# A change to a kernel

A Trainium2 kernel in raw Bass. Each change is traced through the code before it is run; then its result is given, and at the end why.

## The inputs

From the reference program:

~~~python
kernel_name = 'mk_prb_d1_jaxref_r4_14a4fa'
~~~

The reference program's inputs, by name, type and shape:

~~~text
L0_attn_x: float32 [1, 4096, 256]
L0_attn_in_proj_w: float32 [1024, 256]
L0_attn_conv_w: float32 [512, 1, 4]
L0_attn_conv_b: float32 [512]
L0_attn_x_proj_w: float32 [544, 512]
L0_attn_dt_proj_w: float32 [512, 512]
L0_attn_dt_proj_b: float32 [512]
L0_attn_A_log: float32 [512, 16]
L0_attn_D: float32 [512]
L0_attn_out_proj_w: float32 [256, 512]
L0_ffn_gate_w: float32 [256, 8]
L0_ffn_w1: float32 [8, 256, 1024]
L0_ffn_w2: float32 [8, 1024, 256]
~~~

## The kernel

This version passes the check below. Parts that the changes do not touch are left out, as marked.

~~~python
from contextlib import ExitStack
import numpy as np
import concourse.bass as bass
from concourse import mybir
ALU = mybir.AluOpType
ACT = mybir.ActivationFunctionType
F32 = mybir.dt.float32
F32R = mybir.dt.float32r
I32 = mybir.dt.int32
AX_X = mybir.AxisListType.X
P = 128
L = 4096
D = 256
KD = D // P
DI = 512
CT = DI // P
S = 16
TAPS = 4
T = 256
NCH = L // T
TT = T // P
NT = L // P
SQ = 4
NQ = S // SQ
STEPS = CT * NQ
E = 8
F = 1024
FT = F // P
HF = F // 2
SLOTS = 72
GROUPS = NCH // 2
GS = 2 * STEPS
GM = SLOTS // (GROUPS - 2)
BLOCK_AT = [m * GS // GM for m in range(GM - 1)] + [GS - 4]
FOLD_FROM = GS - 4
AHEAD = 2
EPS = 1e-5
SP_CUT = 30.0
PJ_X, PJ_OUT, PJ_Z, PJ_DT, PJ_BC, PJ_SPREAD = 8, 10, 11, 13, 15, 16
PJ_HEAD = 15
def pj_index(J, r):
    if isinstance(J, int) and J == 0 and r < PJ_OUT:
        return PJ_HEAD + r
    if isinstance(J, int) and J >= NCH - 1 and r == PJ_OUT:
        return PJ_HEAD - 1 + 24 * (NCH - 1) + PJ_X + J - (NCH - 1)
    return PJ_HEAD - 1 + 24 * J + r
def pj_ahead(J, r):
    if isinstance(J, int) and J == 0:
        return {PJ_X: 0, PJ_X + 1: 1, PJ_Z: 2, PJ_Z + 1: 3, PJ_DT: 4, PJ_DT + 1: 5, PJ_BC: 6}.get(r, r - PJ_SPREAD + 7)
    return pj_index(J - 1, r)
def spread_use(J, q, i):
    if q < 2:
        return pj_ahead(J, PJ_SPREAD + 4 * q + i)
    return pj_index(J, 4 * (q - 2) + i)
def wait(eng, sem, value):
    if isinstance(value, int) and value <= 0:
        return
    eng.wait_ge(sem, value)
def mamba_moe_kernel(nc, x, in_wT, conv_w, conv_b, xp_w, bc_wT, dt_wT, dt_b, A_log, D_skip, out_wT,
                     gate_w, w1, w2, out):
    with ExitStack() as ctx:
        def sb(name, shape, dt=F32):
            return ctx.enter_context(nc.sbuf_tensor(name, shape, dt))
        def sem(name):
            return ctx.enter_context(nc.semaphore(name))
        xnT_d = nc.dram_tensor("xnT_d", [NCH, P, KD * T], F32, kind="Internal").ap()
        rows_d = nc.dram_tensor("rows_d", [(SLOTS + 8) * P, D], F32, kind="Internal").ap()
        yrows_d = nc.dram_tensor("yrows_d", [SLOTS * P, D], F32, kind="Internal").ap()
        mix_d = nc.dram_tensor("mix_d", [L, D], F32, kind="Internal").ap()
        w2s = sb("w2s", [P, E * FT * D])
        w1s = sb("w1s", [P, 3, KD, HF])
        w_in = sb("w_in", [P, KD, 2 * DI])
        w_dt = sb("w_dt", [P, CT, DI])
        w_bc = sb("w_bc", [P, CT, P])
        w_out = sb("w_out", [P, CT, D])
        ident = sb("ident", [P, P])
        pick = sb("pick", [P, 2 * S], F32R)
        a_neg = sb("a_neg", [P, CT, S])
# ... lines 79 to 81 left out
        dskip = sb("dskip", [P, CT])
        gw = sb("gw", [P, KD, E])
        bc = sb("bc", [P, 2, S, T])
        xnT = sb("xnT", [P, KD, T])
        xres = sb("xres", [P, TT, D])
        xraw = sb("xraw", [P, CT, TAPS - 1 + T])
# ... lines 88 to 95 left out
        bcr = sb("bcr", [P, T], F32R)
        xs = sb("xs", [P, 3, D])
        xsT = sb("xsT", [P, KD, P])
        hT = sb("hT", [P, FT, P])
        pos = sb("pos", [P, 2, NT], I32)
        wgt = sb("wgt", [P, 2, NT])
        slot_e = sb("slot_e", [P, SLOTS + AHEAD], I32)
        xc = dx
        xnT_all = w2s[:, 0:L * KD].rearrange("p (j k t) -> p j k t", k=KD, t=T)
        xn_all = w2s[:, L * KD:].rearrange("p (n d) -> p n d", d=D)
        xw_tmp = delta.rearrange("p a c t -> p (a c t)").rearrange("p (c j) -> p c j", c=CT)
        dtw_tmp = dx.rearrange("p a c t -> p (a c t)").rearrange("p (c j) -> p c j", c=CT)
        w1s_flat = w1s.rearrange("p r k f -> p (r k f)")
        hT_flat = hT.rearrange("p f n -> p (f n)")
        zeros = w1s_flat[:, 0:8 * D]
        stats = w1s_flat[:, 8 * D:8 * D + 6 * NT].rearrange("p (n k) -> p n k", k=6)
# ... lines 112 to 124 left out
        hs = ctx.enter_context(nc.psum_tensor("hs", [P, 2, SQ * T], F32))
        ysum = ctx.enter_context(nc.psum_tensor("ysum", [P, 512], F32))
        pj = ctx.enter_context(nc.psum_tensor("pj", [P, 512], F32))
        m0 = ctx.enter_context(nc.psum_tensor("m0", [P, 512], F32))
        m1 = ctx.enter_context(nc.psum_tensor("m1", [P, 512], F32))
        def hs_bank(J):
            return hs[:, J // 2 % 2, 512 * (J % 2):512 * (J % 2) + 512]
# ... lines 132 to 154 left out
        ys_out = [sem(f"ys_out{i}") for i in range(3)]
        xsT_full, xsT_ready, h_full, h_act, y_full, y_ready = (
            sem("xsT_full"), sem("xsT_ready"), sem("h_full"), sem("h_act"), sem("y_full"), sem("y_ready"))
        pick_in = [sem(f"pick_in{i}") for i in range(4)]
        mix_in = [sem(f"mix_in{i}") for i in range(4)]
        fin_half, fin_ready = sem("fin_half"), sem("fin_ready")
        fin_out = [sem(f"fin_out{i}") for i in range(4)]
        x_t = x.rearrange("(n p) d -> p n d", p=P)
        mix_t = mix_d.rearrange("(n p) d -> p n d", p=P)
        out_t = out.rearrange("(n p) d -> p n d", p=P)
        rows_t = rows_d.rearrange("(n p) d -> n p d", p=P)
        yrows_t = yrows_d.rearrange("(n p) d -> n p d", p=P)
        N_W = 12
        N_CONST = 6
        block = ctx.enter_context(nc.Block())
        @block.sync
        def _(sp):
            for i in range(8):
                nc.sync.dma_start(xn_all[:, 4 * i:4 * i + 4, :], x_t[:, 4 * i:4 * i + 4, :]).then_inc(x_load[i], 16)
            sp.wait_ge(w_load, 16 * N_W)
            for J in range(NCH):
                sp.wait_ge(head_Tcopy, J + 1)
                nc.sync.dma_start(xnT_d[J], xnT_all[:, J].rearrange("p k t -> p (k t)")).then_inc(head_Tstore, 16)
            sp.wait_ge(zero_ready, 1)
            zview = rows_d.rearrange("(b p r) d -> b p (r d)", p=P, r=8)
            for b in range(SLOTS // 8 + 1):
                nc.sync.dma_start(zview[b], zeros).then_inc(zero_stored, 16)
            sp.wait_ge(head_Tstore, 16 * NCH)
            def load_xnT(J):
                nc.sync.dma_start(xnT[:].rearrange("p k t -> p (k t)"),
                                  xnT_d[bass.ds(J, 1), :, :].rearrange("o p n -> (o p) n")).then_inc(xnT_in, 16)
            def expert_of(slot):
                return sp.value_load(slot_e[0:1, bass.ds(slot, 1)], min_val=0, max_val=E - 1)
            def load_w1(e, hf, ring):
                nc.sync.dma_start(w1s[:, ring].rearrange("p k f -> p (k f)"),
                                  w1[bass.ds(2 * e + hf, 1), :, :].rearrange("o p n -> (o p) n")).then_inc(w1_in[ring], 16)
            def load_rows(slot, ring):
                nc.sync.dma_start(xs[:, ring, :], rows_t[bass.ds(slot, 1), :, :].rearrange("o p d -> (o p) d")
                                  ).then_inc(xs_in[ring], 16)
            def load_w2(e):
                nc.sync.dma_start(w2s[:, e * FT * D:(e + 1) * FT * D], w2[e]).then_inc(w2_load, 16)
            def load_mix(n):
                b = n % 4
                sp.wait_ge(mix_out, 16 * (n // TT + 1))
                if n == 0:
                    for r in range(3):
                        sp.wait_ge(w1_in[r], 16 * (2 * SLOTS // 3 + 1))
                    sp.wait_ge(h_full, 2 * SLOTS + 2)
                wait(sp, fin_out[b], 16 * (n // 4))
                nc.sync.dma_start(fin[:, 3 * b, :], mix_t[:, n, :]).then_inc(mix_in[b], 16)
            def store_out(n):
                sp.wait_ge(fin_ready, n + 1)
                nc.sync.dma_start(out_t[:, n, :], fin[:, 3 * (n % 4), :]).then_inc(fin_out[n % 4], 16)
            load_xnT(1)
            sp.wait_ge(gate_done, NT)
            for e in range(E // 2):
                load_w2(e)
            def body(g, first=False, last=False):
                blocks = not (first or last)
                for kk in range(GS):
                    ci, k = kk // STEPS, kk % STEPS
                    J = 2 * g + ci
                    if k == 8 and not last:
                        sp.wait_ge(pj_full, pj_index(J, PJ_Z + 1) + 1)
                        load_xnT(J + 2)
                    if k == 7:
                        if not (first and ci == 0):
                            sp.wait_ge(pj_free, pj_index(J, PJ_OUT) + 1)
                            nc.sync.dma_start(mix_t[:, bass.ds(TT * (J - 1), TT), :], xres[:]).then_inc(mix_out, 16)
                    if k == 10:
                        wait(sp, mix_out, 16 * J)
                        nc.sync.dma_start(xres[:], x_t[:, bass.ds(TT * J, TT), :]).then_inc(xres_in, 16)
                    if blocks:
                        for m in range(GM):
                            block_io(g, kk, m)
                    if last:
                        if kk >= 4:
                            store_out(kk - 4)
                        if kk < NT - TT:
                            load_mix(kk)
            def block_io(g, kk, m):
                slot = GM * (g - 1) + m
                if kk == BLOCK_AT[m] + 1:
                    e, e_next = expert_of(slot + 1), expert_of(slot + 2)
                    sp.wait_ge(h_full, 2 * slot + 3)
                    load_w1(e, 1, (2 * m + 3) % 3)
                    sp.wait_ge(h_full, 2 * slot + 4)
                    load_w1(e_next, 0, (2 * m + 4) % 3)
                    sp.wait_ge(ys_out[(m + 2) % 3], 16 * (4 * (g - 1) + (m + 2) // 3 + 1))
                    load_rows(slot + 2, (m + 2) % 3)
                if kk == BLOCK_AT[m] + 3:
                    sp.wait_ge(y_ready, slot + 2)
                    nc.sync.dma_start(yrows_t[bass.ds(slot, 1), :, :].rearrange("o p d -> (o p) d"),
                                      xs[:, m % 3, :]).then_inc(ys_out[m % 3], 16)
            body(0, first=True)
            sp.wait_ge(route_ready, 1)
            e = expert_of(0)
            load_w1(e, 0, 0)
            load_w1(e, 1, 1)
            load_w1(expert_of(1), 0, 2)
            sp.wait_ge(scattered, 16 * 2 * NT)
            load_rows(0, 0)
            load_rows(1, 1)
            for r in range(3):
                sp.sem_inc(ys_out[r], 16)
            for e in range(E // 2, E):
                load_w2(e)
            with sp.Fori(1, GROUPS - 1) as g:
                body(g)
            body(GROUPS - 1, last=True)
            sp.wait_ge(pj_free, pj_index(NCH, PJ_OUT) + 1)
            nc.sync.dma_start(mix_t[:, TT * (NCH - 1):TT * NCH, :], xres[:]).then_inc(mix_out, 16)
            for n in range(NT - TT, NT):
                load_mix(n)
            for n in range(NT - 4, NT):
                store_out(n)
            for b in range(4):
                sp.wait_ge(fin_out[b], 16 * NT // 4)
            for r in range(AHEAD):
                sp.wait_ge(xs_in[r], 16 * (SLOTS // 3 + 1))
        @block.gpsimd
        def _(pool):
            nc.gpsimd.memset(zeros, 0.0).then_inc(zero_ready, 1)
            nc.gpsimd.memset(ident[:], 0.0)
            nc.gpsimd.memset(half[:, 0, 0:2 * P], 0.0)
            nc.gpsimd.memset(pickf, 0.0).then_inc(const_ready, 1)
            pool.wait_ge(const_ready, 1)
            nc.gpsimd.affine_select(out=ident[:], in_=ident[:], compare_op=ALU.not_equal, fill=1.0, base=0,
                                    pattern=[[-1, P]], channel_multiplier=1)
            nc.gpsimd.affine_select(out=upper, in_=upper, compare_op=ALU.is_ge, fill=1.0, base=0,
                                    pattern=[[-1, P]], channel_multiplier=1)
            nc.gpsimd.memset(ones, 1.0).then_inc(const_ready, 1)
            nc.gpsimd.affine_select(out=pickf, in_=pickf, compare_op=ALU.not_equal, fill=1.0, base=0,
                                    pattern=[[-1, 2 * S]], channel_multiplier=1).then_inc(const_ready, 1)
            pool.wait_ge(const_ready, 3)
            nc.gpsimd.affine_select(out=pickf, in_=pickf, compare_op=ALU.not_equal, fill=1.0, base=-2 * S,
                                    pattern=[[-1, 2 * S]], channel_multiplier=1).then_inc(const_ready, 1)
            nc.gpsimd.iota(em8i, pattern=[[1, E]], base=-E, channel_multiplier=0).then_inc(const_ready, 1)
            nc.gpsimd.iota(sloti, pattern=[[1, SLOTS]], base=0, channel_multiplier=0).then_inc(const_ready, 1)
            def scatter(n, c):
                nc.gpsimd.indirect_dma_start(
                    out=rows_d, out_offset=bass.IndirectOffsetOnAxis(ap=pos[:, c, n:n + 1], axis=0),
                    in_=xn_all[:, n, :], in_offset=None).then_inc(scattered, 16)
            def gather(n):
                b = n % 4
                wait(pool, fin_ready, n - 3)
                for c in range(2):
                    nc.gpsimd.indirect_dma_start(
                        out=fin[:, 3 * b + 1 + c, :], out_offset=None, in_=yrows_d,
                        in_offset=bass.IndirectOffsetOnAxis(ap=pos[:, c, n:n + 1], axis=0)).then_inc(pick_in[b], 16)
            def make_u(g, kk):
                ci, k = kk // STEPS, kk % STEPS
                J, c, q = 2 * g + ci, k // NQ, k % NQ
                K = GS * g + kk
                if k == 0:
                    pool.wait_ge(dx_ready, J + 1)
                if c == 0:
                    pool.wait_ge(pj_free, spread_use(J, q, 1) + 1)
                wait(pool, scan_done, K - 1)
                nc.gpsimd.tensor_tensor(
                    u[:, kk % 2, :].rearrange("p (s t) -> p s t", s=SQ),
                    dx[:, ci, c, :].unsqueeze(1).broadcast_to([P, SQ, T]),
                    bc[:, 0, SQ * q:SQ * q + SQ, :], ALU.mult).then_inc(u_done, 1)
            def halve(g, kk):
                K = GS * g + kk
                pool.wait_ge(mul_done, K + 1)
                if not (isinstance(K, int) and K < GS):
                    pool.wait_ge(sum_done, K - 3)
                nc.gpsimd.tensor_tensor(half[:, kk % 4, :], prod[:, kk % 2, 0:SQ * T // 2],
                                        prod[:, kk % 2, SQ * T // 2:SQ * T], ALU.add).then_inc(half_done, 1)
            def gate(g, ci, c):
                J = 2 * g + ci
                pool.wait_ge(y_skip, CT * J + c + 1)
                nc.gpsimd.tensor_tensor(gz[:, ci % 2, c, :], xin[:, ci % 2, c, :], gz[:, ci % 2, c, :],
                                        ALU.mult).then_inc(gated, 1)
            def body(g, first=False, last=False):
                for kk in range(GS):
                    if not (last and kk == GS - 1):
                        make_u(g if kk < GS - 1 else g + 1, (kk + 1) % GS)
                    if kk == 0 and not first:
                        halve(g - 1, GS - 1)
                    if kk > 0 and not last and not (first and kk - 1 < FOLD_FROM):
                        halve(g, kk - 1)
                    if (first or last) and kk % 4 == 1 and not (first and kk == 1):
                        gate(g, (kk - 5) // STEPS, (kk // 4 - 1) % CT)
                    if not (first or last) and kk % 4 == 3:
                        gate(g, (kk - 7) // STEPS, (kk // 4 - 1) % CT)
                    if first and kk >= 4:
                        if kk == 4:
                            pool.wait_ge(route_ready, 1)
                            pool.wait_ge(zero_stored, 16 * (SLOTS // 8 + 1))
                        for i in range(3 * (kk - 4), min(3 * (kk - 3), 2 * NT)):
                            scatter(i // 2, i % 2)
                    if last and kk == 1:
                        for r in range(3):
                            pool.wait_ge(ys_out[r], 16 * (SLOTS // 3 + 1))
                            pool.wait_ge(w1_in[r], 16 * (2 * SLOTS // 3 + 1))
                    if last and kk >= 1:
                        gather(kk - 1)
# ... lines 354 to 361 left out
        def _(act):
            def load(dst, src, s=w_load):
                nc.scalar.dma_start(dst, src).then_inc(s, 16)
# ... lines 365 to 379 left out
            def copy_T(J):
                act.wait_ge(head_T, J + 1)
                nc.scalar.activation(xnT_all[:, J].rearrange("p k t -> p (k t)"), hs_bank(J), ACT.Copy
                                     ).then_inc(head_Tcopy, 1)
            def copy_wm(jt):
                act.wait_ge(wm_full, jt + 1)
                nc.scalar.activation(w_dt[:, jt, :], (m0, m1)[jt % 2][:], ACT.Copy).then_inc(wm_free, 1)
            def copy_x(J, pair):
                act.wait_ge(pj_full, pj_ahead(J, PJ_X + pair) + 1)
                if pair == 0:
                    act.wait_ge(halo_ready, J + 1)
                nc.scalar.activation(xraw[:, 2 * pair:2 * pair + 2, TAPS - 1:],
                                     pj[:].rearrange("p (c t) -> p c t", c=2), ACT.Copy).then_inc(pj_free, 1)
            def silus(J, ci):
                for pair in range(2):
                    act.wait_ge(pj_full, pj_ahead(J, PJ_Z + pair) + 1)
                    nc.scalar.activation(gz[:, ci, 2 * pair:2 * pair + 2, :],
                                         pj[:].rearrange("p (c t) -> p c t", c=2), ACT.Silu).then_inc(pj_free, 1)
                for c in range(CT):
                    act.wait_ge(conv_done, CT * J + c + 1)
                    nc.scalar.activation(xin[:, ci, c, :], xc[:, ci, c, :], ACT.Silu,
                                         bias=cb[:, c:c + 1]).then_inc(xin_ready, 1)
                nc.scalar.preload_act_table_set("natural_log_exp_and_others")
            def softplus(J, par):
                act.wait_ge(sp_min, J + 1)
                nc.scalar.activation(xc[:, par], xc[:, par], ACT.Exp).then_inc(sp_exp, 1)
                act.wait_ge(sp_exp, J + 1)
                nc.scalar.activation(xc[:, par], xc[:, par], ACT.Ln, bias=1.0).then_inc(sp_ln, 1)
            def spread_copy(J, q, first=False):
                for i in range(4):
                    act.wait_ge(pj_full, spread_use(J, q, i) + 1)
                    if i == 0 and not first:
                        act.wait_ge(u_done, STEPS * (J - 1) + STEPS - NQ + q + 1)
                        act.wait_ge(mul_done, STEPS * (J - 1) + STEPS - NQ + q + 1)
                    s0 = SQ * q + 2 * (i % 2)
                    nc.scalar.activation(bc[:, i // 2, s0:s0 + 2, :].rearrange("p s t -> p (s t)"),
                                         pj[:], ACT.Copy).then_inc(pj_free, 1)
            def decay(g, kk):
                ci, k = kk // STEPS, kk % STEPS
                J, c, q = 2 * g + ci, k // NQ, k % NQ
                if k == 0:
                    act.wait_ge(delta_ready, J + 1)
                wait(act, mul_done, GS * g + kk - 1)
                for s in range(SQ):
                    ins = nc.scalar.activation(hs[:, kk % 2, s * T:(s + 1) * T], delta[:, ci, c, :], ACT.Exp,
                                               scale=a_neg[:, c, SQ * q + s:SQ * q + s + 1])
                ins.then_inc(exp_done, 1)
# ... lines 427 to 445 left out
            def body(g, first=False, last=False):
                for kk in range(GS):
                    ci, k = kk // STEPS, kk % STEPS
                    J = 2 * g + ci
                    if not (last and kk == GS - 1):
                        decay(g if kk < GS - 1 else g + 1, (kk + 1) % GS)
                    if first and kk == 2:
                        act.wait_ge(gap_ready, 1)
                        nc.scalar.activation(small[3], small[3], ACT.Exp).then_inc(gap_exp, 1)
                    prep = not (last and ci == 1)
                    if k < 2:
                        spread_copy(J, 2 + k, first and ci == 0)
                    if prep:
                        if k == 2 or k == 3:
                            copy_x(J + 1, k - 2)
                        if k == 7:
                            silus(J + 1, 1 - ci)
                        if k == 11:
                            softplus(J + 1, 1 - ci)
                        if k >= 14:
                            spread_copy(J + 1, k - 14)
                    for m in range(GM):
                        if not (first or last) and kk == BLOCK_AT[m] + 1:
                            slot = GM * (g - 1) + m
                            act.wait_ge(y_full, slot + 1)
                            for hf in range(2):
                                act.wait_ge(h_full, 2 * slot + hf + 3)
                                nc.scalar.activation(
                                    hT[:, 4 * hf:4 * hf + 4, :].rearrange("p f n -> p (f n)"),
                                    (m1, m0)[hf][:], ACT.Gelu_apprx_tanh).then_inc(h_act, 1)
                            nc.scalar.preload_act_table_set("natural_log_exp_and_others")
            act.sem_inc(h_act, 2)
            body(0, first=True)
            with act.Fori(1, GROUPS - 1) as g:
# ... lines 480 to 482 left out
        def _(dve):
# ... lines 484 to 497 left out
            def then(ins):
                count[0] += 1
                ins.then_inc(rt, 1)
                dve.wait_ge(rt, count[0])
# ... lines 502 to 509 left out
            with dve.Fori(0, NT // 4) as i:
                for j in range(4):
                    row = xn_all[:, bass.ds(4 * i + j, 1), :].rearrange("p o d -> p (o d)")
                    nc.vector.tensor_scalar(row, row, mv[:, bass.ds(4 * i + j, 1), 0:1].rearrange("p o k -> p (o k)"),
                                            rstd[:, bass.ds(4 * i + j, 1)], ALU.subtract, ALU.mult
                                            ).then_inc(xn_ready, 1)
            def v(i):
                return w1s_flat[:, D * i:D * i + NT * E].rearrange("p (n e) -> p n e", e=E)
            lg = m1[:, 0:NT * E].rearrange("p (n e) -> p n e", e=E)
            shape = [P, NT, E]
            em8_b = em8.unsqueeze(1).broadcast_to(shape)
            def over_e(a):
                return a.unsqueeze(2).broadcast_to(shape)
# ... lines 523 to 539 left out
            def place():
# ... lines 541 to 544 left out
                dve.wait_ge(prefix_ready, 1)
                below = m0[:, 0:256].rearrange("p (n e) -> p n e", e=E)
                total = m0[:, 256:512].rearrange("p (n e) -> p n e", e=E)
                for e in range(E):
                    ins = nc.vector.tensor_tensor_scan(v(6)[:, :, e], ones[:, 0:NT], total[:, :, e], 0.0, ALU.mult, ALU.add)
# ... lines 550 to 587 left out
            def copy_delta(J, ci, pair):
                dve.wait_ge(pj_full, pj_ahead(J, PJ_DT + pair) + 1)
                for j in range(2):
                    c = 2 * pair + j
                    ins = nc.vector.tensor_scalar(delta[:, ci, c, :], pj[:, T * j:T * j + T], dtb[:, c:c + 1], None,
                                                  ALU.add)
                ins.then_inc(pj_free, 1)
            def cut(J, ci):
                dve.wait_ge(pj_free, pj_ahead(J, PJ_DT + 1) + 1)
                nc.vector.tensor_scalar(xc[:, ci], delta[:, ci], SP_CUT, None, ALU.min).then_inc(sp_min, 1)
            def split_bc(J):
                dve.wait_ge(pj_full, pj_ahead(J, PJ_BC) + 1)
                nc.vector.tensor_copy(bcr[:], pj[:, 0:T]).then_inc(bcr_round, 1)
                dve.wait_ge(bcr_round, J + 1)
                ins = nc.vector.tensor_tensor(bcr[2 * S:4 * S, :], pj[2 * S:4 * S, 0:T],
                                              bcr[2 * S:4 * S, :].bitcast(F32), ALU.subtract)
                ins.then_inc(pj_free, 1)
            def finish_delta(J, ci):
                dve.wait_ge(sp_ln, J + 1)
                nc.vector.tensor_tensor(delta[:, ci], delta[:, ci], xc[:, ci], ALU.max).then_inc(delta_ready, 1)
                dve.wait_ge(delta_ready, J + 1)
                nc.vector.tensor_tensor(dx[:, ci], delta[:, ci], xin[:, ci], ALU.mult).then_inc(dx_ready, 1)
            def skip_term(g, ci, c):
                J = 2 * g + ci
                dve.wait_ge(sum_done, STEPS * J + NQ * c + NQ)
                nc.vector.scalar_tensor_tensor(out=xin[:, ci % 2, c, :], in0=xin[:, ci % 2, c, :], scalar=dskip[:, c:c + 1],
                                               in1=ysum[:, 0:T], op0=ALU.mult, op1=ALU.add).then_inc(y_skip, 1)
            def add_experts(n):
                b = n % 4
                acc = fin[:, 3 * b, :]
                dve.wait_ge(mix_in[b], 16 * (n // 4 + 1))
                dve.wait_ge(pick_in[b], 32 * (n // 4 + 1))
                nc.vector.scalar_tensor_tensor(out=acc, in0=fin[:, 3 * b + 1, :], scalar=wgt[:, 0, n:n + 1], in1=acc,
                                               op0=ALU.mult, op1=ALU.add).then_inc(fin_half, 1)
                dve.wait_ge(fin_half, n + 1)
                nc.vector.scalar_tensor_tensor(out=acc, in0=fin[:, 3 * b + 2, :], scalar=wgt[:, 1, n:n + 1], in1=acc,
                                               op0=ALU.mult, op1=ALU.add).then_inc(fin_ready, 1)
            def add_x(J):
                dve.wait_ge(pj_full, pj_index(J + 1, PJ_OUT) + 1)
                dve.wait_ge(xres_in, 16 * (J + 1))
                ins = nc.vector.tensor_tensor(xres[:].rearrange("p n d -> p (n d)"), pj[:],
                                              xres[:].rearrange("p n d -> p (n d)"), ALU.add)
                ins.then_inc(pj_free, 1)
            conv(0, 0, 0, True)
            conv(0, 0, 1)
            dve.wait_ge(a_exp, 1)
            nc.vector.tensor_scalar(a_neg[:], a_neg[:], -1.0, None, ALU.mult).then_inc(a_ready, 1)
            copy_delta(0, 0, 0)
            copy_delta(0, 0, 1)
            cut(0, 0)
            split_bc(0)
            finish_delta(0, 0)
            def body(g, first=False, last=False):
                blocks = not (first or last)
                for kk in range(GS):
                    ci, k = kk // STEPS, kk % STEPS
                    J, c, q = 2 * g + ci, k // NQ, k % NQ
                    K = GS * g + kk
                    prep = not (last and ci == 1)
                    dve.wait_ge(exp_done, K + 1)
                    dve.wait_ge(u_done, K + 1)
                    at_zero = first and ci == 0
                    if not at_zero:
                        dve.wait_ge(carry_saved, K - STEPS + 1)
                    for s in range(SQ):
                        h = hs[:, kk % 2, s * T:(s + 1) * T]
                        start = 0.0 if at_zero else carry[:, c, SQ * q + s:SQ * q + s + 1]
                        ins = nc.vector.tensor_tensor_scan(h, h, u[:, kk % 2, s * T:(s + 1) * T], start, ALU.mult, ALU.add)
                    ins.then_inc(scan_done, 1)
                    if (first or last) and kk % 4 == 1 and not (first and kk == 1):
                        skip_term(g, (kk - 5) // STEPS, (kk // 4 - 1) % CT)
                    if not (first or last) and kk % 4 == 3:
                        skip_term(g, (kk - 7) // STEPS, (kk // 4 - 1) % CT)
                    if first and kk == 1:
                        choose()
                    if first and kk == 2:
                        place()
                    if k == 5 and not at_zero:
                        add_x(J - 1)
                    if prep:
                        if k == 4 or k == 5:
                            conv(J + 1, 1 - ci, k - 4)
                        if k == 8 or k == 10:
                            copy_delta(J + 1, 1 - ci, (k - 8) // 2)
                        if k == 10:
                            cut(J + 1, 1 - ci)
                        if k == 11:
                            split_bc(J + 1)
                        if k == 13:
                            finish_delta(J + 1, 1 - ci)
                    for m in range(GM):
                        if blocks and kk == BLOCK_AT[m]:
                            slot = GM * (g - 1) + m
                            dve.wait_ge(xsT_full, slot + 1)
                            dve.wait_ge(h_full, 2 * slot + 2)
                            nc.vector.tensor_copy(xsT[:].rearrange("p k n -> p (k n)"), m0[:, 0:KD * P]
                                                  ).then_inc(xsT_ready, 1)
                    if last and kk >= 3:
                        add_experts(kk - 3)
                    dve.wait_ge(scan_done, K + 1)
                    nc.vector.tensor_copy(carry[:, c, SQ * q:SQ * q + SQ],
                                          hs[:, kk % 2, :].rearrange("p (s t) -> p s t", s=SQ)[:, :, T - 1]
                                          ).then_inc(carry_saved, 1)
                    if c == 0:
                        dve.wait_ge(pj_free, spread_use(J, q, 3) + 1)
                    if blocks or (first and kk - 2 >= FOLD_FROM) or (last and kk < 2):
                        dve.wait_ge(half_done, K - 1 - FOLD_FROM)
                    else:
                        wait(dve, sum_done, K - 1)
                    nc.vector.tensor_tensor(prod[:, kk % 2, :], hs[:, kk % 2, :],
                                            bc[:, 1, SQ * q:SQ * q + SQ, :].rearrange("p s t -> p (s t)"),
                                            ALU.mult).then_inc(mul_done, 1)
                    for m in range(GM):
                        if blocks and kk == BLOCK_AT[m] + 2:
                            slot = GM * (g - 1) + m
                            dve.wait_ge(y_full, slot + 2)
                            nc.vector.tensor_copy(xs[:, m % 3, :], m1[:, 0:D]).then_inc(y_ready, 1)
            dve.sem_inc(y_ready, 1)
            body(0, first=True)
            with dve.Fori(1, GROUPS - 1) as g:
                body(g)
            body(GROUPS - 1, last=True)
            skip_term(GROUPS - 1, 1, CT - 1)
            add_x(NCH - 1)
            for n in range(GS - 3, NT):
                add_experts(n)
        @block.tensor
        def _(pe):
            def head_transpose(J):
                wait(pe, head_Tcopy, J - 3)
                for tt in range(TT):
                    pe.wait_ge(xn_ready, TT * J + tt + 1)
                    for kd in range(KD):
                        ins = nc.tensor.transpose(hs_bank(J)[:, kd * T + tt * P:kd * T + tt * P + P],
                                                  xn_all[:, TT * J + tt, kd * P:kd * P + P], ident[:])
                ins.then_inc(head_T, 1)
            def merge(jt):
                wait(pe, wm_free, jt - 1)
                for it in range(CT):
                    ins = nc.tensor.matmul((m0, m1)[jt % 2][:], xw_tmp[:, it, P * jt:P * jt + P], dtw_tmp[:, it, :],
                                           start=(it == 0), stop=(it == CT - 1))
                ins.then_inc(wm_full, 1)
            def logits(n):
                if n == 0:
                    pe.wait_ge(head_Tcopy, NCH)
                    pe.wait_ge(wm_free, CT)
                for kd in range(KD):
                    ins = nc.tensor.matmul(m1[:, E * n:E * n + E], xnT_all[:, n // TT, kd, P * (n % TT):P * (n % TT) + P],
                                           gw[:, kd, :], start=(kd == 0), stop=(kd == KD - 1))
                ins.then_inc(gate_done, 1)
            def prefixes():
                pe.wait_ge(mask_ready, 1)
                mask = w1s_flat[:, 5 * D:5 * D + NT * E]
                nc.tensor.matmul(m0[:, 0:256], upper, mask, start=True, stop=True)
                nc.tensor.matmul(m0[:, 256:512], ones, mask, start=True, stop=True).then_inc(prefix_ready, 1)
            def in_proj(J, r, m):
                wait(pe, pj_free, pj_ahead(J, r))
                rows = xnT
                if isinstance(J, int) and J == 0:
                    rows = xnT_all[:, 0]
                elif m == 0:
                    pe.wait_ge(xnT_in, 16 * J)
                for j in range(2):
                    for kd in range(KD):
                        ins = nc.tensor.matmul(pj[:, T * j:T * j + T], w_in[:, kd, P * (m + j):P * (m + j + 1)],
                                               rows[:, kd, :], start=(kd == 0), stop=(kd == KD - 1))
                ins.then_inc(pj_full, 1)
            def delta_proj(J, ci, pair):
                wait(pe, pj_free, pj_ahead(J, PJ_DT + pair))
                if pair == 0:
                    pe.wait_ge(xin_ready, CT * (J + 1))
                for j in range(2):
                    e0 = P * (2 * pair + j)
                    for c in range(CT):
                        ins = nc.tensor.matmul(pj[:, T * j:T * j + T], w_dt[:, c, e0:e0 + P], xin[:, ci, c, :],
                                               start=(c == 0), stop=(c == CT - 1))
                ins.then_inc(pj_full, 1)
            def bc_proj(J, ci):
                wait(pe, pj_free, pj_ahead(J, PJ_BC))
                for c in range(CT):
                    ins = nc.tensor.matmul(pj[:, 0:T], w_bc[:, c, :], xin[:, ci, c, :],
                                           start=(c == 0), stop=(c == CT - 1))
                ins.then_inc(pj_full, 1)
            def spread(J, q, i):
                wait(pe, pj_free, spread_use(J, q, i))
                for j in range(2):
                    row = S * (i // 2) + SQ * q + 2 * (i % 2) + j
                    ins = nc.tensor.matmul(pj[:, T * j:T * j + T], pick[:, row:row + 1].broadcast_to([P, P]), bcr[:],
                                           start=True, stop=True)
                ins.then_inc(pj_full, 1)
            def out_proj(J, ci):
                wait(pe, pj_free, pj_index(J + 1, PJ_OUT))
                pe.wait_ge(gated, CT * (J + 1))
                for tt in range(TT):
                    for c in range(CT):
                        ins = nc.tensor.matmul(pj[:, D * tt:D * tt + D], gz[:, ci, c, P * tt:P * tt + P], w_out[:, c, :],
                                               start=(c == 0), stop=(c == CT - 1))
                ins.then_inc(pj_full, 1)
            def sum_states(g, kk, folded):
                K = GS * g + kk
                q = kk % NQ
                if folded:
                    pe.wait_ge(half_done, K - FOLD_FROM + 1)
                else:
                    pe.wait_ge(mul_done, K + 1)
                if q == 0:
                    wait(pe, y_skip, 2 * CT * g + kk // NQ)
                n = 2 if folded else 4
                for j in range(n):
                    src = half[:, kk % 4, T * j:T * j + T] if folded else prod[:, kk % 2, T * j:T * j + T]
                    ins = nc.tensor.matmul(ysum[:, 0:T], ident[:], src,
                                           start=(q == 0 and j == 0), stop=(q == NQ - 1 and j == n - 1))
                ins.then_inc(sum_done, 1)
            def block_T(g, m):
                slot = GM * (g - 1) + m
                pe.wait_ge(xs_in[m % 3], 16 * (4 * (g - 1) + m // 3 + 1))
                pe.wait_ge(h_act, 2 * slot + 2)
                for kd in range(KD):
                    ins = nc.tensor.transpose(m0[:, P * kd:P * kd + P], xs[:, m % 3, P * kd:P * kd + P], ident[:])
                ins.then_inc(xsT_full, 1)
            def block_h(g, m, i):
                slot = GM * (g - 1) + m
                hf = i // 2
                if i == 0:
                    pe.wait_ge(y_ready, slot + 1)
                    pe.wait_ge(xsT_ready, slot + 1)
                hi = 2 * m + hf
                if i % 2 == 0:
                    pe.wait_ge(w1_in[hi % 3], 16 * (8 * (g - 1) + hi // 3 + 1))
                for f in (2 * (i % 2), 2 * (i % 2) + 1):
                    for kd in range(KD):
                        ins = nc.tensor.matmul((m1, m0)[hf][:, P * f:P * f + P], w1s[:, hi % 3, kd, P * f:P * f + P],
                                               xsT[:, kd, :], start=(kd == 0), stop=(kd == KD - 1))
                if i % 2 == 1:
                    ins.then_inc(h_full, 1)
            def block_y(g, m, i, e):
                slot = GM * (g - 1) + m
                if i == 0:
                    pe.wait_ge(h_act, 2 * slot + 4)
                for f in (2 * i, 2 * i + 1):
                    ins = nc.tensor.matmul(m1[:, 0:D], hT[:, f, :], w2s[:, bass.ds(e * (FT * D) + f * D, D)],
                                           start=(f == 0), stop=(f == FT - 1))
                if i == 3:
                    ins.then_inc(y_full, 1)
            def block_quarter(g, kk, i, e):
                for m in range(GM):
                    if kk == BLOCK_AT[m] + 1:
                        block_h(g, m, i)
                    if kk == BLOCK_AT[m] + 2:
                        block_y(g, m, i, e)
            pe.wait_ge(const_ready, N_CONST)
            pe.wait_ge(w_first, 32)
            head_transpose(0)
            pe.wait_ge(head_Tcopy, 1)
            in_proj(0, PJ_X, 0)
            head_transpose(1)
            head_transpose(2)
            in_proj(0, PJ_X + 1, 2)
            head_transpose(3)
            head_transpose(4)
            in_proj(0, PJ_Z, 4)
            pe.wait_ge(w_load, 16 * N_W)
            for jt in range(CT):
                merge(jt)
            in_proj(0, PJ_Z + 1, 6)
            for J in range(5, NCH):
                head_transpose(J)
            delta_proj(0, 0, 0)
            for n in range(4):
                logits(n)
            delta_proj(0, 0, 1)
            for n in range(4, 8):
                logits(n)
            bc_proj(0, 0)
            pe.wait_ge(pick_ready, 1)
            for i in range(8):
                for n in range(8 + 3 * i, 11 + 3 * i):
                    logits(n)
                if i == 0:
                    pe.wait_ge(pj_free, pj_ahead(0, PJ_BC) + 1)
                spread(0, i // 4, i % 4)
            def body(g, first=False, last=False):
                blocks = not (first or last)
                for kk in range(GS):
                    ci, k = kk // STEPS, kk % STEPS
                    J = 2 * g + ci
                    prep = not (last and ci == 1)
                    e = None
                    if blocks:
                        for m in range(GM):
                            if kk == BLOCK_AT[m] + 2:
                                e = pe.value_load(slot_e[0:1, bass.ds(GM * (g - 1) + m, 1)], min_val=0, max_val=E - 1)
                    if first and kk == 2:
                        prefixes()
                    if blocks:
                        for m in range(GM):
                            if kk == BLOCK_AT[m]:
                                block_T(g, m)
                    for i in range(4):
                        if k < 2:
                            spread(J, 2 + k, i)
                        if prep and k >= 14:
                            spread(J + 1, k - 14, i)
                        if blocks:
                            block_quarter(g, kk, i, e)
                    if prep and (k == 2 or k == 3):
                        in_proj(J + 1, PJ_X + k - 2, 2 * (k - 2))
                    if k == 5 and not (first and ci == 0):
                        out_proj(J - 1, 1 - ci)
                    if prep:
                        if k == 6:
                            in_proj(J + 1, PJ_Z, 4)
                        if k == 7:
                            in_proj(J + 1, PJ_Z + 1, 6)
                        if k == 8 or k == 10:
                            delta_proj(J + 1, 1 - ci, (k - 8) // 2)
                        if k == 11:
                            bc_proj(J + 1, 1 - ci)
                    if blocks:
                        if kk < 3:
                            sum_states(g - 1, kk - 3 + GS, True)
                        else:
                            sum_states(g, kk - 3, True)
                    if first:
                        if 1 <= kk <= FOLD_FROM:
                            sum_states(g, kk - 1, False)
                        if kk - 3 >= FOLD_FROM:
                            sum_states(g, kk - 3, True)
                    if last:
                        if kk == 0:
                            sum_states(g - 1, GS - 3, True)
                            sum_states(g - 1, GS - 2, True)
                        if kk == 1:
                            sum_states(g - 1, GS - 1, True)
                        if kk >= 1:
                            sum_states(g, kk - 1, False)
            pe.sem_inc(h_full, 2)
            pe.sem_inc(y_full, 1)
            body(0, first=True)
            pe.wait_ge(w2_load, 16 * E)
            with pe.Fori(1, GROUPS - 1) as g:
                body(g)
            body(GROUPS - 1, last=True)
            sum_states(GROUPS - 1, GS - 1, False)
            out_proj(NCH - 1, 1)
_INS = {
    "x": (L, D), "in_wT": (D, 2 * DI), "conv_w": (DI, 1, TAPS), "conv_b": (DI,), "xp_w": (DI, DI),
    "bc_wT": (DI, 2 * S), "dt_wT": (DI, DI), "dt_b": (DI,), "A_log": (DI, S), "D_skip": (DI,),
    "out_wT": (DI, D), "gate_w": (D, E), "w1": (2 * E, P, KD * HF), "w2": (E, P, FT * D),
}
def kernel(L0_attn_x, L0_attn_in_proj_w, L0_attn_conv_w, L0_attn_conv_b, L0_attn_x_proj_w, L0_attn_dt_proj_w,
           L0_attn_dt_proj_b, L0_attn_A_log, L0_attn_D, L0_attn_out_proj_w, L0_ffn_gate_w, L0_ffn_w1, L0_ffn_w2):
    import concourse.bacc as bacc
    from concourse.bass_utils import run_bass_kernel_spmd
    w1 = np.asarray(L0_ffn_w1).reshape(E, KD, P, 2, HF).transpose(0, 3, 2, 1, 4).reshape(2 * E, P, KD * HF)
    w2 = np.asarray(L0_ffn_w2).reshape(E, FT, P, D).transpose(0, 2, 1, 3).reshape(E, P, FT * D)
    xp = np.asarray(L0_attn_x_proj_w)
    arrays = {
        "x": np.asarray(L0_attn_x).reshape(L, D), "in_wT": np.asarray(L0_attn_in_proj_w).T,
        "conv_w": L0_attn_conv_w, "conv_b": L0_attn_conv_b, "xp_w": xp[:DI], "bc_wT": xp[DI:].T,
        "dt_wT": np.asarray(L0_attn_dt_proj_w).T, "dt_b": L0_attn_dt_proj_b, "A_log": L0_attn_A_log,
        "D_skip": L0_attn_D, "out_wT": np.asarray(L0_attn_out_proj_w).T, "gate_w": L0_ffn_gate_w, "w1": w1, "w2": w2,
    }
    arrays = {k: np.ascontiguousarray(a) for k, a in arrays.items()}
    nc = bacc.Bacc("TRN2", target_bir_lowering=False, num_devices=1)
    aps = [nc.dram_tensor(k, shape, F32, kind="ExternalInput").ap() for k, shape in _INS.items()]
    out = nc.dram_tensor("out", (L, D), F32, kind="ExternalOutput").ap()
    mamba_moe_kernel(nc, *aps, out)
    r = run_bass_kernel_spmd(nc, [arrays], core_ids=[0])
    return r.results[0]["out"].reshape(1, L, D)
~~~

## The check

Each version is built for the chip and then run in the instruction-level simulator with its race detector on. The run must end, and the outputs must be finite and agree with the reference within bounds. A version can fail by a data race, a semaphore race, a deadlock, NaN or inf, wrong values, a read of memory that it has not written, or a refusal by the build. The simulator fills memory that was never written with NaN and refuses most reads of bytes that still belong to an earlier tile.

## Change 1, to the kernel above

~~~diff
--- before.py
+++ after.py
@@ -226,13 +226,15 @@
                         nc.sync.dma_start(xres[:], x_t[:, bass.ds(TT * J, TT), :]).then_inc(xres_in, 16)
                     if blocks:
                         for m in range(GM):
-                            block_io(g, kk, m)
+                            block_loads(g, kk, m)
+                        for m in range(GM):
+                            store_block(g, kk, m)
                     if last:
                         if kk >= 4:
                             store_out(kk - 4)
                         if kk < NT - TT:
                             load_mix(kk)
-            def block_io(g, kk, m):
+            def block_loads(g, kk, m):
                 slot = GM * (g - 1) + m
                 if kk == BLOCK_AT[m] + 1:
                     e, e_next = expert_of(slot + 1), expert_of(slot + 2)
@@ -242,6 +244,8 @@
                     load_w1(e_next, 0, (2 * m + 4) % 3)
                     sp.wait_ge(ys_out[(m + 2) % 3], 16 * (4 * (g - 1) + (m + 2) // 3 + 1))
                     load_rows(slot + 2, (m + 2) % 3)
+            def store_block(g, kk, m):
+                slot = GM * (g - 1) + m
                 if kk == BLOCK_AT[m] + 3:
                     sp.wait_ge(y_ready, slot + 2)
                     nc.sync.dma_start(yrows_t[bass.ds(slot, 1), :, :].rearrange("o p d -> (o p) d"),
@@ -671,7 +675,7 @@
                             copy_delta(J + 1, 1 - ci, (k - 8) // 2)
                         if k == 10:
                             cut(J + 1, 1 - ci)
-                        if k == 11:
+                        if k == 12:
                             split_bc(J + 1)
                         if k == 13:
                             finish_delta(J + 1, 1 - ci)
@@ -680,7 +684,7 @@
                             slot = GM * (g - 1) + m
                             dve.wait_ge(xsT_full, slot + 1)
                             dve.wait_ge(h_full, 2 * slot + 2)
-                            nc.vector.tensor_copy(xsT[:].rearrange("p k n -> p (k n)"), m0[:, 0:KD * P]
+                            nc.vector.tensor_copy(xsT[:].rearrange("p k n -> p (k n)"), m1[:, 0:KD * P]
                                                   ).then_inc(xsT_ready, 1)
                     if last and kk >= 3:
                         add_experts(kk - 3)
@@ -698,10 +702,10 @@
                                             bc[:, 1, SQ * q:SQ * q + SQ, :].rearrange("p s t -> p (s t)"),
                                             ALU.mult).then_inc(mul_done, 1)
                     for m in range(GM):
-                        if blocks and kk == BLOCK_AT[m] + 2:
+                        if blocks and kk == BLOCK_AT[m] + 3:
                             slot = GM * (g - 1) + m
                             dve.wait_ge(y_full, slot + 2)
-                            nc.vector.tensor_copy(xs[:, m % 3, :], m1[:, 0:D]).then_inc(y_ready, 1)
+                            nc.vector.tensor_copy(xs[:, m % 3, :], m0[:, 0:D]).then_inc(y_ready, 1)
             dve.sem_inc(y_ready, 1)
             body(0, first=True)
             with dve.Fori(1, GROUPS - 1) as g:
@@ -801,16 +805,17 @@
             def block_T(g, m):
                 slot = GM * (g - 1) + m
                 pe.wait_ge(xs_in[m % 3], 16 * (4 * (g - 1) + m // 3 + 1))
-                pe.wait_ge(h_act, 2 * slot + 2)
+                pe.wait_ge(h_act, 2 * slot + 1)
                 for kd in range(KD):
-                    ins = nc.tensor.transpose(m0[:, P * kd:P * kd + P], xs[:, m % 3, P * kd:P * kd + P], ident[:])
+                    ins = nc.tensor.transpose(m1[:, P * kd:P * kd + P], xs[:, m % 3, P * kd:P * kd + P], ident[:])
                 ins.then_inc(xsT_full, 1)
             def block_h(g, m, i):
                 slot = GM * (g - 1) + m
                 hf = i // 2
                 if i == 0:
+                    pe.wait_ge(xsT_ready, slot + 1)
+                if i == 2:
                     pe.wait_ge(y_ready, slot + 1)
-                    pe.wait_ge(xsT_ready, slot + 1)
                 hi = 2 * m + hf
                 if i % 2 == 0:
                     pe.wait_ge(w1_in[hi % 3], 16 * (8 * (g - 1) + hi // 3 + 1))
@@ -825,7 +830,7 @@
                 if i == 0:
                     pe.wait_ge(h_act, 2 * slot + 4)
                 for f in (2 * i, 2 * i + 1):
-                    ins = nc.tensor.matmul(m1[:, 0:D], hT[:, f, :], w2s[:, bass.ds(e * (FT * D) + f * D, D)],
+                    ins = nc.tensor.matmul(m0[:, 0:D], hT[:, f, :], w2s[:, bass.ds(e * (FT * D) + f * D, D)],
                                            start=(f == 0), stop=(f == FT - 1))
                 if i == 3:
                     ins.then_inc(y_full, 1)
@@ -883,13 +888,6 @@
                         for m in range(GM):
                             if kk == BLOCK_AT[m]:
                                 block_T(g, m)
-                    for i in range(4):
-                        if k < 2:
-                            spread(J, 2 + k, i)
-                        if prep and k >= 14:
-                            spread(J + 1, k - 14, i)
-                        if blocks:
-                            block_quarter(g, kk, i, e)
                     if prep and (k == 2 or k == 3):
                         in_proj(J + 1, PJ_X + k - 2, 2 * (k - 2))
                     if k == 5 and not (first and ci == 0):
@@ -903,6 +901,13 @@
                             delta_proj(J + 1, 1 - ci, (k - 8) // 2)
                         if k == 11:
                             bc_proj(J + 1, 1 - ci)
+                    for i in range(4):
+                        if k < 2:
+                            spread(J, 2 + k, i)
+                        if prep and k >= 14:
+                            spread(J + 1, k - 14, i)
+                        if blocks:
+                            block_quarter(g, kk, i, e)
                     if blocks:
                         if kk < 3:
                             sum_states(g - 1, kk - 3 + GS, True)
~~~

### Trace

1. Hunks, in the diff's order.
 - SP body: one loop over `block_io` becomes a loop over `block_loads`, then a loop over `store_block`. Touches `w1s`, `xs`, `yrows_d`, `w1_in`, `xs_in`, `ys_out`.
 - SP definitions: the function is split in two; its waits keep their text.
 - DVE: `split_bc(J + 1)` moves from k 11 to k 12 (`bcr`, `pj`, `pj_free`).
 - DVE: the copy into `xsT` reads m1 instead of m0.
 - DVE: the copy of y reads m0 instead of m1, and runs at `BLOCK_AT[m] + 3` instead of + 2.
 - PE `block_T`: writes m1; the `h_act` wait drops to `2 * slot + 1`.
 - PE `block_h`: the `y_ready` wait moves from i 0 to i 2.
 - PE `block_y`: writes m0.
 - PE body: the spread/quarter loop moves after the projections.

2. Constants. GS = 32, GROUPS = 8, GM = 72 / 6 = 12. BLOCK_AT = 0, 2, 5, 8, 10, 13, 16, 18, 21, 24, 26, 28. Gaps of 2 stand between m = 0 and 1, 3 and 4, 6 and 7, 9 and 10, 10 and 11.

3. SP split. Is the order of stores and loads within one kk significant? The load of block m runs at `kk == BLOCK_AT[m] + 1`, the store of block m-1 at `kk == BLOCK_AT[m-1] + 3`. With a gap of 2 both fall on the same kk: m = 1 loads at 3 and m = 0 stores at 3. In the old loop m = 0 came first, so the store was issued first. Now `block_loads(g, 3, 1)` precedes `store_block(g, 3, 0)`.
 The loads contain `sp.wait_ge(ys_out[(m + 2) % 3], 16 * (4 * (g - 1) + (m + 2) // 3 + 1))`. For g = 1, m = 1 this is `ys_out[0] >= 16 * (0 + 1 + 1) = 32`.
 Increments of `ys_out[0]`: `sp.sem_inc(ys_out[r], 16)` gives 16. The other printed increment is the store `.then_inc(ys_out[m % 3], 16)`, and for slot 0 that sits behind this wait in SP's own stream. Earlier stores on ring 0: none, since slot 0 is the first slot of the first block group. The value stands at 16 and the wait needs 32.

4. Could the previous trip avoid it? For m = 0, kk = 1: `ys_out[2] >= 16 * (0 + 0 + 1) = 16`, met by the initial increment. So SP passes kk 1, has nothing to store at kk 2, and reaches kk 3. For a gap of 3, m = 2 at B = 5: loads at kk 6, store of m = 1 at kk 5, so those would be ordered. A middle gap-2 case, m = 4 (kk 11): ring 0, value 16 * (4(g-1) + 3), needing slot 3's store, which is also issued later at kk 11. The same cycle appears at each gap of 2. On the last trip m = 11, ring 1, kk 29 the pattern repeats.

5. Does SP get as far as that wait? In `block_loads(1, 3, 1)`, slot = 1, it first waits `h_full >= 5`, then `>= 6`. PE starts `h_full` at 2; slot 0 adds 2 at kk 1, slot 1 adds 2 at kk 3. Slot 1's second half waits for `y_ready >= 2`, which DVE gives at the end of its kk 3 after `y_full >= 2` from PE's kk 2. Whether these can all run is taken up next; if they cannot, SP stalls still earlier.

6. PE kk 3 against DVE kk 3. DVE's kk 3 needs `exp_done` and `u_done` from iteration kk 2 of ACT and Pool, `pj_free` for q = 3 spreads issued by PE at kk 1, and `half_done >= K - 29`, the halve of K - 2, made in Pool's kk 2. `skip_term` at kk 3 needs `sum_done >= 32g`; PE's kk 2 ran `sum_states(g - 1, 31, True)`, which makes it 32g. None needs PE's kk 3. So `y_ready` arrives and `h_full` reaches 6. SP then stops on `ys_out[0]`.

7. Bank swap: could a PSUM fault come earlier? `block_T(slot)` waits `h_act >= 2 * slot + 1`. ACT adds 2 at the start and two per slot, so that value means the first Gelu of slot-1, which reads m1 (`(m1, m0)[hf]`), has completed. m1 is then free. The DVE copy follows `xsT_full`, and `block_h` i = 0 follows `xsT_ready`. In m0, half 1 of `block_h` follows `y_ready >= slot + 1`, the copy of slot-1's y. `block_y` follows `h_act >= 2 * slot + 4`, both Gelus. The Trainium skill on PSUM requires two engines to be kept apart by bank; these waits do so.

8. First use of m1 and m0 by blocks: for slot 0, `block_T` passes `h_act >= 1` on the initial increment. Earlier DVE reads of router data in m1 and m0 (`choose`, `place`, partly left out) precede routing; PE waits `xs_in[0]`, whose load follows `scattered` and `route_ready`. The left-out part of `place` holds the route increment, so this rests on the printed waits only.

9. `xs`: the later y copy writes `xs[:, m % 3]`, read by `block_T` and complete at `xsT_full`, which DVE has awaited. The store waits `y_ready >= slot + 2`, now met at DVE's kk B + 3, the same kk as SP's store. No conflict there.

10. `split_bc` at k 12: `bc_proj` at k 11 fills `pj`; the next `pj` user is the spread at k 14, which waits `pj_free`. Spreads of the old `bcr` ran at k 0 and 1, before that `pj_full` count. It closes. The moved quarter loop: spreads run at k 0, 1, 14, 15, while projections run at k 2 to 11, so the `pj` order is unchanged.

11. Consequence of step 3: SP stops in group 1 at kk 3, before `load_rows(3, 0)`. `block_T` for m = 3 waits `xs_in[0] >= 16 * 2`, which only that load can complete, so PE stops at kk 8 and DVE, ACT and Pool follow. The Trainium skill on hangs names an unsatisfiable set of semaphore waits as such a cause.

12. Weighing: the bank moves, the relaxed `h_act` wait and the `split_bc` shift close on printed waits. The SP split puts a wait in front of the only increment that can satisfy it, in one engine's own order, on every schedule and at the first gap-2 pair. The forecast is a deadlock in the first trip of the middle loop.

Verdict before the run: it deadlocks (chance of passing: 2 in 100).

### Result

The version deadlocked.

~~~text
DeadlockException: Deadlock detected!
simulate(): machine quiescent with 11 timeline(s) still parked — deadlock:
  Core 0: SP waits for an instruction of its own.
  The program has branches, so an instruction said to be still to come may never run.
  Core 0: SP is stuck at I-8456 (FusedRegOps, just before kernel.py:192): ys_out0 (Sem166) is 16 and must be >= 32. SP I-308 (DMACopy, kernel.py:251) would add 16, but comes 3 instructions after this wait, on the same engine; 3 more instructions would add to it.
  Core 0: DVE is stuck at I-4500 (TensorScalarPtr, kernel.py:596): pj_full (Sem144) is 75 and must be >= 76. PE I-6327 (Matmult, kernel.py:779) adds 1 on each pass of its loop, and PE is stuck in that loop at I-8641; 81 more instructions would add to it.
  Core 0: PL is stuck at I-1558 (EventSemaphore, just before kernel.py:327): mul_done (Sem139) is 40 and must be >= 41. DVE I-4253 (TensorTensor, kernel.py:701) adds 1 on each pass of its loop, an
~~~

## Trying a fix

Step 3 found this fault. SP holds at `ys_out0` 16 against 32 in `block_loads(1, 3, 1)`, and its DMACopy I-308 is the store placed behind that wait. The stores must be issued before the loads of the same kk, which also covers step 4's other pairs.

~~~diff
--- before.py
+++ after.py
@@ -227,7 +227,7 @@
                     if blocks:
                         for m in range(GM):
+                            store_block(g, kk, m)
+                        for m in range(GM):
                             block_loads(g, kk, m)
-                        for m in range(GM):
-                            store_block(g, kk, m)
                     if last:
                         if kk >= 4:
~~~

A load and a store share a kk only where the store belongs to the earlier block, so stores first restores the needed order at every gap of 2. The hidden risk is the later y copy: at such a kk PE's second half waits for `y_ready` from DVE's same kk. The projections now precede that wait, and DVE's other inputs come from earlier steps, so it should close. The bank swap closes on printed waits. Chance of passing: 88 in 100.

The patched version passed the check.

The run confirms that the cycle is gone and that the check finds no second fault behind it; the patched version was not run on a chip. The patch cures the fault. It keeps the two functions, but SP again issues the instructions in the order it had before the change, so loads ahead of stores are given up. Only the `ys_out` wait and `load_rows` need to follow the store; the `load_w1` calls could stay ahead. No moved hunk was run alone.

## Why change 1 failed

The rule comes from the code: an engine cannot pass a wait whose missing increment only its own later instruction can bring. Before the change, `block_io` handled the earlier block first, so at each shared kk its store was issued before the later block's loads.

The Trainium skill on DMA has the issuing sequencer perform a DMA's waits before dispatch, so a chip would hang too (not run).

The trace in hindsight. Steps 3 and 4 decided it, and the first also gave the reason at the first pair. The stop of PE at kk 8 in step 11 fits the message: the `pj_full` count DVE lacks is `pj_index(2, PJ_DT) + 1`, 14 + 48 + 13 + 1, and the `mul_done` count Pool lacks is that of K = 40, which is kk 8 of g = 1.

Step 8 rested partly on left-out lines of `place` and `choose`, so its words "on the printed waits only", and the try's sentence that the bank swap closes on printed waits, claim too much for the first use of m0 and m1 by the blocks. The bank swap and the lower `h_act` wait of step 7, the later y copy of step 9 and the later `split_bc` and moved quarter loop of step 10 all stand in the patched version, which passed. That bears out their closing together; the run tested none of them alone.

To carry over. When a loop body that mixes loads and stores is split into two loops on one engine, list for each trip where both fall due which wait is met by an increment of that same engine, and check that the incrementing instruction still comes first.
